# A change to a kernel

A Trainium2 kernel in Tile for eight cores. Each change is traced through the code before it is run; then its result is given, and at the end why.

## The inputs

From the reference program:

~~~python
kernel_name = 'mk_xattn_seq_d1_seqx_r2_fa052a'
~~~

The reference program's inputs, by name, type and shape, before any split over the cores:

~~~text
x: bfloat16 [16, 512, 640]
ctx_2048: bfloat16 [16, 512, 1024]
L0_xattn_to_q_w: bfloat16 [640, 640]
L0_xattn_to_k_w: bfloat16 [1024, 640]
L0_xattn_to_v_w: bfloat16 [1024, 640]
L0_xattn_to_k_object_w: bfloat16 [1024, 640]
L0_xattn_to_v_object_w: bfloat16 [1024, 640]
L0_xattn_to_k_others_w: bfloat16 [1024, 640]
L0_xattn_to_v_others_w: bfloat16 [1024, 640]
L0_xattn_to_k_ip_w: bfloat16 [1024, 640]
L0_xattn_to_v_ip_w: bfloat16 [1024, 640]
L0_xattn_to_out_w: bfloat16 [640, 640]
L0_xattn_to_out_b: bfloat16 [640]
~~~

## The kernel

This version passes the check below.

~~~python
from contextlib import ExitStack
import concourse.bass as bass
from concourse import mybir
from concourse.libnrt import (
    PhysicalAddress,
    get_dma_mask_from_physical,
    logical_to_physical_core_id,
)
from concourse.masks import make_identity
BF = mybir.dt.bfloat16
F32 = mybir.dt.float32
AF = mybir.ActivationFunctionType
ALU = mybir.AluOpType
AX = mybir.AxisListType
PFX = "L0_xattn_to_"
SCALE = 32.0 ** -0.5
GROUPS = [list(range(8))]
SEGS = [("txt", 0, 77), ("obj", 77, 81), ("oth", 81, 85), ("ip", 85, 512)]
WK = {"txt": PFX + "k_w", "obj": PFX + "k_object_w", "oth": PFX + "k_others_w", "ip": PFX + "k_ip_w"}
WV = {"txt": PFX + "v_w", "obj": PFX + "v_object_w", "oth": PFX + "v_others_w", "ip": PFX + "v_ip_w"}
def input_shard_spec():
    allc = ("core_a", "core_b", "hbm")
    return {"x": (allc, None, None), "ctx_2048": (allc, None, None)}
def send_to_rank0(tc, cc, sem, gather, src, slot_of, store):
    for arm in tc.SwitchCoreId([mybir.EngineType.Pool, mybir.EngineType.SP], n=256):
        rank = arm.logical % 8
        first = arm.logical - rank
        node = arm.node_id_4
        me = int(arm) % 128
        zero = logical_to_physical_core_id(first, node, trn_type="TRN2")
        if rank == 0:
            total = 0
            for r in range(1, 8):
                ps = logical_to_physical_core_id(first + r, node, trn_type="TRN2")
                total += bin(get_dma_mask_from_physical(ps, zero)).count("1")
            cc.wait_inc(sem, total, acquire=[gather])
            store()
        else:
            pa = PhysicalAddress.from_phys(zero, node_id=node)
            cc.remote_dma(
                slot_of(rank), src, remote_sem=sem, pid=pa.pnc, routing_id=pa.rid,
                dma_engine_mask=get_dma_mask_from_physical(me, zero),
            )
def plain_attention(tc, ins, emit_out):
    nc = tc.nc
    x, ctx = ins["x"], ins["ctx_2048"]
    with ExitStack() as st:
        cst = st.enter_context(tc.tile_pool(name="pl_c", bufs=1))
        wp = st.enter_context(tc.tile_pool(name="pl_w", bufs=2))
        io = st.enter_context(tc.tile_pool(name="pl_io", bufs=1))
        wk = st.enter_context(tc.tile_pool(name="pl_t", bufs=2))
        ps = st.enter_context(tc.tile_pool(name="pl_ps", bufs=2, space=bass.MemoryType.PSUM))
        ident = cst.tile([128, 128], BF, name="pl_ident")
        make_identity(nc, ident[:])
        wq = cst.tile([128, 5, 640], BF, name="pl_wq")
        nc.sync.dma_start(out=wq[:], in_=ins[PFX + "q_w"].rearrange("(k p) n -> p k n", p=128))
        wo = cst.tile([128, 5, 640], BF, name="pl_wo")
        nc.sync.dma_start(out=wo[:], in_=ins[PFX + "out_w"].rearrange("(k p) n -> p k n", p=128))
        bias = cst.tile([128, 640], BF, name="pl_bias")
        nc.sync.dma_start(out=bias[:], in_=ins[PFX + "out_b"][:].unsqueeze(0).to_broadcast([128, 640]))
        for b in range(2):
            xs = io.tile([128, 4, 640], BF, name="pl_xs")
            nc.sync.dma_start(out=xs[:], in_=x[b].rearrange("(t p) c -> p t c", p=128))
            cs = io.tile([128, 4, 1024], BF, name="pl_cs")
            nc.sync.dma_start(out=cs[:], in_=ctx[b].rearrange("(t p) c -> p t c", p=128))
            xT = io.tile([128, 5, 512], BF, name="pl_xT")
            cT = io.tile([128, 8, 512], BF, name="pl_cT")
            for dst, srct, n in ((xT, xs, 5), (cT, cs, 8)):
                for k in range(n):
                    for t in range(4):
                        pt = ps.tile([128, 128], BF, name="pl_tp")
                        nc.tensor.transpose(pt[:], srct[:, t, k * 128:(k + 1) * 128], ident[:])
                        nc.vector.tensor_copy(dst[:, k, t * 128:(t + 1) * 128], pt[:])
            QT = io.tile([128, 5, 512], BF, name="pl_QT")
            KT = io.tile([128, 5, 512], BF, name="pl_KT")
            for c in range(5):
                pq = ps.tile([128, 512], F32, name="pl_mm")
                for k in range(5):
                    nc.tensor.matmul(pq[:], wq[:, k, c * 128:(c + 1) * 128], xT[:, k, :], start=(k == 0), stop=(k == 4))
                nc.scalar.copy(QT[:, c, :], pq[:])
            V = io.tile([128, 4, 640], BF, name="pl_V")
            cTm = io.tile([128, 8, 4, 128], BF, name="pl_cTm")
            nc.vector.memset(cTm[:], 0.0)
            for si, (s, lo, hi) in enumerate(SEGS):
                h1 = min(hi, 128)
                nc.vector.tensor_copy(cTm[:, :, si, lo:h1], cT[:, :, lo:h1])
            for s, lo, hi in SEGS:
                w = wp.tile([128, 8, 640], BF, name="pl_wkv")
                nc.sync.dma_start(out=w[:], in_=ins[WK[s]].rearrange("(k p) n -> p k n", p=128))
                for c in range(5):
                    pk = ps.tile([128, 512], F32, name="pl_mm")
                    for k in range(8):
                        nc.tensor.matmul(pk[:, lo:hi], w[:, k, c * 128:(c + 1) * 128], cT[:, k, lo:hi], start=(k == 0), stop=(k == 7))
                    nc.scalar.copy(KT[:, c, lo:hi], pk[:, lo:hi])
            vacc = io.tile([128, 640], F32, name="pl_vacc")
            for si, (s, lo, hi) in enumerate(SEGS):
                w = wp.tile([128, 8, 640], BF, name="pl_wkv")
                nc.sync.dma_start(out=w[:], in_=ins[WV[s]].rearrange("(k p) n -> p k n", p=128))
                for t in range(4 if s == "ip" else 1):
                    for h0 in (0, 320):
                        pv = ps.tile([128, 512], F32, name="pl_mm")
                        for k in range(8):
                            lhs = cTm[:, k, si, :] if t == 0 else cT[:, k, t * 128:(t + 1) * 128]
                            nc.tensor.matmul(pv[:, :320], lhs, w[:, k, h0:h0 + 320], start=(k == 0), stop=(k == 7))
                        if t > 0:
                            nc.vector.tensor_copy(V[:, t, h0:h0 + 320], pv[:, :320])
                        elif si == 0:
                            nc.vector.tensor_copy(vacc[:, h0:h0 + 320], pv[:, :320])
                        elif si < 3:
                            nc.vector.tensor_tensor(vacc[:, h0:h0 + 320], pv[:, :320], vacc[:, h0:h0 + 320], ALU.add)
                        else:
                            nc.vector.tensor_tensor(V[:, 0, h0:h0 + 320], pv[:, :320], vacc[:, h0:h0 + 320], ALU.add)
            for qt in range(4):
                attn = wk.tile([128, 640], BF, name="pl_attn")
                for h in range(20):
                    g, r0 = h // 4, 32 * (h % 4)
                    s_ps = ps.tile([128, 512], F32, name="pl_mm")
                    nc.tensor.matmul(s_ps[:], QT[r0:r0 + 32, g, qt * 128:(qt + 1) * 128], KT[r0:r0 + 32, g, :], start=True, stop=True)
                    m = wk.tile([128, 4], F32, name="pl_m")
                    for si, (s, lo, hi) in enumerate(SEGS):
                        nc.vector.tensor_reduce(m[:, si:si + 1], s_ps[:, lo:hi], AX.X, ALU.max)
                    nm = wk.tile([128, 4], F32, name="pl_nm")
                    nc.vector.tensor_scalar(nm[:], m[:], -SCALE, None, ALU.mult)
                    l = wk.tile([128, 4], F32, name="pl_l")
                    p = wk.tile([128, 512], BF, name="pl_p")
                    for si, (s, lo, hi) in enumerate(SEGS):
                        nc.scalar.activation(p[:, lo:hi], s_ps[:, lo:hi], AF.Exp, bias=nm[:, si:si + 1], scale=SCALE, accum_out=l[:, si:si + 1])
                    rl = wk.tile([128, 4], F32, name="pl_rl")
                    nc.vector.reciprocal(rl[:], l[:])
                    pn = wk.tile([128, 512], BF, name="pl_pn")
                    for si, (s, lo, hi) in enumerate(SEGS):
                        nc.vector.tensor_scalar(pn[:, lo:hi], p[:, lo:hi], rl[:, si:si + 1], None, ALU.mult)
                    pt = ps.tile([128, 4, 128], BF, name="pl_tp")
                    for t in range(4):
                        nc.tensor.transpose(pt[:, t, :], pn[:, t * 128:(t + 1) * 128], ident[:])
                    pT = wk.tile([128, 4, 128], BF, name="pl_pT")
                    nc.vector.tensor_copy(pT[:], pt[:])
                    po = ps.tile([128, 32], F32, name="pl_po")
                    for t in range(4):
                        nc.tensor.matmul(po[:], pT[:, t, :], V[:, t, h * 32:(h + 1) * 32], start=(t == 0), stop=(t == 3))
                    nc.scalar.copy(attn[:, h * 32:(h + 1) * 32], po[:])
                pa = ps.tile([128, 5, 128], BF, name="pl_tp")
                for k in range(5):
                    nc.tensor.transpose(pa[:, k, :], attn[:, k * 128:(k + 1) * 128], ident[:])
                aT = wk.tile([128, 5, 128], BF, name="pl_aT")
                nc.vector.tensor_copy(aT[:], pa[:])
                ob = wk.tile([128, 640], BF, name="pl_ob", bufs=3)
                xb = wk.tile([128, 640], F32, name="pl_xb")
                nc.vector.tensor_tensor(xb[:], xs[:, qt, :], bias[:], ALU.add)
                for h0 in (0, 320):
                    pj = ps.tile([128, 512], F32, name="pl_mm")
                    for k in range(5):
                        nc.tensor.matmul(pj[:, :320], aT[:, k, :], wo[:, k, h0:h0 + 320], start=(k == 0), stop=(k == 4))
                    nc.vector.tensor_tensor(ob[:, h0:h0 + 320], pj[:, :320], xb[:, h0:h0 + 320], ALU.add)
                emit_out(b, qt, ob)
def kernel(tc, ins, outs):
    nc = tc.nc
    out = outs[0].rearrange("b s c -> (b s) c")
    gather = nc.dram_tensor("gather", [8, 8, 128, 640], BF)
    with tc.collective(replica_groups=GROUPS, shared_outs=[gather[:]], sems=8) as cc:
        cc.wait_entry_barrier(synchronizes=[gather[:]])
        def emit_out(b, qt, ob):
            n = b * 4 + qt
            nc.sync.dma_start(out=out[n * 128:(n + 1) * 128, :], in_=ob[:])
            send_to_rank0(tc, cc, cc.sems[n], gather[:, n], ob[:], lambda r: gather[r, n],
                          lambda: nc.sync.dma_start(
                              out=out.rearrange("(r n p) c -> r n p c", r=8, n=8)[1:8, n], in_=gather[1:8, n]))
        plain_attention(tc, ins, emit_out)
~~~

## The check

Each version is built for the chip and then run in the instruction-level simulator with its race detector on. The run must end, and the outputs must be finite and agree with the reference within bounds. A version can fail by a data race, a semaphore race, a deadlock, NaN or inf, wrong values, a read of memory that it has not written, or a refusal by the build. The simulator fills memory that was never written with NaN and refuses most reads of bytes that still belong to an earlier tile. Tile gives a tile its slot at its first write; tiles of one tag take their slots in the order in which the code first writes them, while other ready work may be reordered; a deadlock over slots is found when the kernel is built.

## Change 1, to the kernel above

~~~diff
--- before.py
+++ after.py
@@ -153,6 +153,288 @@
                         nc.tensor.matmul(pj[:, :320], aT[:, k, :], wo[:, k, h0:h0 + 320], start=(k == 0), stop=(k == 4))
                     nc.vector.tensor_tensor(ob[:, h0:h0 + 320], pj[:, :320], xb[:, h0:h0 + 320], ALU.add)
                 emit_out(b, qt, ob)
+Q_W, OUT_W, OUT_B = PFX + "q_w", PFX + "out_w", PFX + "out_b"
+KSEG = ["txt", "obj", "oth"]
+KT_ORDER = [3, 0, 1, 2]
+PE_GHZ = 1.95
+def fast_attention(tc, ins, emit_out):
+    nc = tc.nc
+    x, ctx = ins["x"], ins["ctx_2048"]
+    st = ExitStack()
+    cst = st.enter_context(tc.tile_pool(name="c", bufs=1))
+    big = st.enter_context(tc.tile_pool(name="big", bufs=4))
+    wks_p = st.enter_context(tc.tile_pool(name="wks", bufs=2))
+    qk_p = st.enter_context(tc.tile_pool(name="qk", bufs=2))
+    p_p = st.enter_context(tc.tile_pool(name="p", bufs=36))
+    t_p = st.enter_context(tc.tile_pool(name="t", bufs=3))
+    o_p = st.enter_context(tc.tile_pool(name="o", bufs=2))
+    s_ps = st.enter_context(tc.tile_pool(name="sps", bufs=5, space=bass.MemoryType.PSUM))
+    m_ps = st.enter_context(tc.tile_pool(name="mps", bufs=3, space=bass.MemoryType.PSUM))
+    rl_all = cst.tile([128, 8, 20, 4], F32, name="rl_all")
+    xs = big.tile([128, 2, 16, 160], BF, name="big")
+    cs0 = big.tile([128, 16, 256], BF, name="big")
+    cs1 = big.tile([128, 16, 256], BF, name="big")
+    wvip = big.tile([128, 8, 640], BF, name="big")
+    wq = cst.tile([128, 5, 640], BF, name="wq")
+    wkip = cst.tile([128, 8, 640], BF, name="wkip")
+    wo = cst.tile([128, 5, 640], BF, name="wo")
+    bias = cst.tile([128, 640], BF, name="bias")
+    def tview(dram, n):
+        return dram.rearrange("(qb qi) (cb r) -> cb qi qb r", qi=32, cb=4)
+    def wview(dram, t):
+        return dram.rearrange("(cb t ci) n -> cb ci t n", cb=4, t=t)
+    def load4(eng, dst, view):
+        for cb in range(4):
+            eng.dma_start(out=dst[32 * cb:32 * cb + 32], in_=view[cb])
+    wks = {}
+    def load_wks(ct):
+        for s in KSEG:
+            w = wks_p.tile([128, 8, 128], BF, name="wks_" + s)
+            load4(nc.sync, w, wview(ins[WK[s]], 8)[:, :, :, ct * 128:(ct + 1) * 128])
+            wks[ct, s] = w
+    load4(nc.sync, xs[:, 0], tview(x[0], 5))
+    load4(nc.scalar, cs0, tview(ctx[0], 8))
+    load4(nc.gpsimd, wq, wview(ins[Q_W], 5))
+    load4(nc.gpsimd, wkip, wview(ins[WK["ip"]], 8))
+    load4(nc.sync, cs1, tview(ctx[1], 8))
+    load_wks(0)
+    load4(nc.sync, wvip, wview(ins[WV["ip"]], 8))
+    load_wks(1)
+    ident = cst.tile([128, 128], BF, name="ident")
+    make_identity(nc, ident[:])
+    xT = [cst.tile([128, 5, 512], BF, name=f"xT{b}") for b in range(2)]
+    cT = [cst.tile([128, 8, 512], BF, name=f"cT{b}") for b in range(2)]
+    rem = cst.tile([128, 8, 86], BF, name="rem")
+    txt = cst.tile([128, 8, 154], BF, name="txt")
+    sml = cst.tile([128, 8, 96], BF, name="sml")
+    oo = cst.tile([128, 8, 16], BF, name="oo")
+    nc.gpsimd.memset(sml[:], 0.0)
+    def blk_t(dst, src, t, r):
+        nc.vector.transpose(dst[:, t, :].rearrange("p (a c) -> p a c", c=32), src[:, :, t * 32:(t + 1) * 32])
+    def packs(b):
+        c = cT[b]
+        nc.gpsimd.tensor_copy(rem[:, :, b * 43:(b + 1) * 43], c[:, :, 469:512])
+        nc.gpsimd.tensor_copy(txt[:, :, b * 77:(b + 1) * 77], c[:, :, 0:77])
+        nc.gpsimd.tensor_copy(oo[:, :, b * 4:b * 4 + 4], c[:, :, 77:81])
+        nc.gpsimd.tensor_copy(oo[:, :, 8 + b * 4:8 + b * 4 + 4], c[:, :, 81:85])
+    for t in range(5):
+        blk_t(xT[0], xs[:, 0], t, 160)
+    for t in range(8):
+        blk_t(cT[0], cs0, t, 256)
+    for t in range(8):
+        blk_t(cT[1], cs1, t, 256)
+    packs(0)
+    packs(1)
+    nc.gpsimd.tensor_copy(sml[:, :, 0:26], txt[:, :, 128:154])
+    nc.gpsimd.tensor_copy(sml[:, :, 32:40], oo[:, :, 0:8])
+    nc.gpsimd.tensor_copy(sml[:, :, 64:72], oo[:, :, 8:16])
+    vip = [cst.tile([128, 3, 20, 33], BF, name=f"vip{b}") for b in range(2)]
+    vmix = [cst.tile([128, 4, 20, 33], BF, name=f"vmix{b}") for b in range(2)]
+    srem = cst.tile([128, 20, 33], BF, name="srem")
+    stxt = cst.tile([128, 20, 33], BF, name="stxt")
+    ssml = cst.tile([128, 20, 33], BF, name="ssml")
+    for v in vmix:
+        nc.gpsimd.memset(v[:], 0.0)
+    for v in vip:
+        nc.gpsimd.memset(v[:, :, :, 32:33], 1.0)
+    for v in (srem, stxt, ssml):
+        nc.gpsimd.memset(v[:, :, 32:33], 1.0)
+    QT, KT = {}, {}
+    kts = cst.tile([128, 5, 85], BF, name="kts")
+    def q_proj(b, ct):
+        ps = m_ps.tile([128, 512], F32, name="mm")
+        for k in range(5):
+            nc.tensor.matmul(ps[:], wq[:, k, ct * 128:(ct + 1) * 128], xT[b][:, k, :], start=(k == 0), stop=(k == 4))
+        q = qk_p.tile([128, 512], BF, name=f"QT")
+        nc.vector.tensor_copy(q[:], ps[:])
+        QT[b, ct] = q
+    def k_tile(b, ct):
+        if (b, ct) not in KT:
+            KT[b, ct] = qk_p.tile([128, 512], BF, name=f"KT")
+        return KT[b, ct]
+    def k_ip(b, ct):
+        ps = m_ps.tile([128, 512], F32, name="mm")
+        for k in range(8):
+            nc.tensor.matmul(ps[:, :427], wkip[:, k, ct * 128:(ct + 1) * 128], cT[b][:, k, 85:512], start=(k == 0), stop=(k == 7))
+        kt = k_tile(b, ct)
+        nc.vector.tensor_copy(kt[:, :427], ps[:, :427])
+        if b == 1:
+            nc.gpsimd.tensor_copy(kt[:, 427:512], kts[:, ct, :])
+    def k_small(ct):
+        ps = m_ps.tile([128, 512], F32, name="mm")
+        v = ps[:, :170].rearrange("p (b n) -> p b n", b=2)
+        for s, lo, n, src in (("txt", 0, 77, txt[:, :, :]), ("obj", 77, 4, oo[:, :, 0:8]), ("oth", 81, 4, oo[:, :, 8:16])):
+            w = wks[ct, s]
+            for k in range(8):
+                nc.tensor.matmul(v[:, :, lo:lo + n], w[:, k, :], src[:, k, :].rearrange("p (b n) -> p b n", b=2), start=(k == 0), stop=(k == 7))
+        kt = k_tile(0, ct)
+        nc.vector.tensor_copy(kt[:, 427:512], v[:, 0, :])
+        nc.vector.tensor_copy(kts[:, ct, :], v[:, 1, :])
+        if ct + 2 < 5:
+            load_wks(ct + 2)
+    def v_block(lhs, w, m, dst, h0):
+        ps = m_ps.tile([128, 512], F32, name="mm")
+        for k in range(8):
+            nc.tensor.matmul(ps[:m, :320], lhs[:, k, :], w[:, k, h0:h0 + 320], start=(k == 0), stop=(k == 7))
+        nc.vector.tensor_copy(dst[:m, h0 // 32:h0 // 32 + 10, 0:32], ps[:m, :320].rearrange("p (h d) -> p h d", d=32))
+    def v_small(h0):
+        ps = m_ps.tile([128, 512], F32, name="mm")
+        for k in range(8):
+            for j, s in enumerate(KSEG):
+                nc.tensor.matmul(ps[32 * j:32 * j + 32, :320], sml[:, k, 32 * j:32 * j + 32], wv[s][:, k, h0:h0 + 320], start=(k == 0), stop=(k == 7), tile_position=(0, 32 * j))
+        nc.vector.tensor_copy(ssml[:96, h0 // 32:h0 // 32 + 10, 0:32], ps[:96, :320].rearrange("p (h d) -> p h d", d=32))
+    def v_moves():
+        for b in range(2):
+            nc.sync.dma_start(out=vmix[b][0:43, 0], in_=srem[b * 43:(b + 1) * 43])
+        nc.sync.dma_start(out=vmix[0][43:120, 1], in_=stxt[0:77])
+        nc.sync.dma_start(out=vmix[1][43:94, 1], in_=stxt[77:128])
+        nc.sync.dma_start(out=vmix[1][94:120, 1], in_=ssml[0:26])
+        for b in range(2):
+            nc.sync.dma_start(out=vmix[b][120:124, 2], in_=ssml[32 + 4 * b:36 + 4 * b])
+            nc.sync.dma_start(out=vmix[b][124:128, 3], in_=ssml[64 + 4 * b:68 + 4 * b])
+    P = {}
+    def burst(b, g, kt):
+        tiles = [s_ps.tile([128, 512], F32, name="s") for _ in range(4)]
+        for j in range(4):
+            r = slice(32 * j, 32 * j + 32)
+            nc.tensor.matmul(tiles[j][:], KT[b, g][r, kt * 128:(kt + 1) * 128], QT[b, g][r, :], start=True, stop=True)
+        for j in range(4):
+            p = p_p.tile([128, 512], BF, name="P")
+            nc.scalar.activation(p[:], tiles[j][:], AF.Exp, scale=SCALE)
+            P[b, g, kt, j] = p
+    attn = {}
+    def pv(b, g, qt):
+        if g == 0:
+            attn[b, qt] = o_p.tile([128, 640], BF, name="attn", bufs=5)
+        t = t_p.tile([128, 4, 4, 32], BF, name="t")
+        n = b * 4 + qt
+        qs = slice(qt * 128, (qt + 1) * 128)
+        for u in range(2):
+            ps = m_ps.tile([128, 512], F32, name="mm")
+            o = ps[:, :264].rearrange("p (h s d) -> p h s d", h=2, s=4)
+            for i in range(2):
+                j = 2 * u + i
+                h = 4 * g + j
+                nc.tensor.matmul(o[:, i], P[b, g, 3, j][:, qs], vmix[b][:, :, h, :], start=True, stop=False)
+                for kt in range(3):
+                    nc.tensor.matmul(o[:, i, 0, :], P[b, g, kt, j][:, qs], vip[b][:, kt, h, :], start=False, stop=(kt == 2))
+            rl = rl_all[:, n, 4 * g + 2 * u:4 * g + 2 * u + 2, :]
+            nc.vector.reciprocal(rl, o[:, :, :, 32])
+            nc.vector.tensor_tensor(t[:, 2 * u:2 * u + 2], o[:, :, :, 0:32], rl.unsqueeze(3).to_broadcast([128, 2, 4, 32]), ALU.mult)
+        t2 = t_p.tile([128, 4, 2, 32], BF, name="t2")
+        nc.vector.tensor_tensor(t2[:], t[:, :, 0:2, :], t[:, :, 2:4, :], ALU.add)
+        nc.vector.tensor_tensor(attn[b, qt][:, g * 128:(g + 1) * 128].rearrange("p (h d) -> p h d", d=32), t2[:, :, 0, :], t2[:, :, 1, :], ALU.add)
+    XB = {}
+    def resid(b, qt):
+        xn = o_p.tile([128, 640], BF, name="xn")
+        nc.sync.dma_start(out=xn[:], in_=x[b, qt * 128:(qt + 1) * 128, :])
+        xb = o_p.tile([128, 640], F32, name="xb")
+        nc.gpsimd.tensor_tensor(xb[:], xn[:], bias[:], ALU.add)
+        XB[b, qt] = xb
+    def out_proj(b, qt):
+        pt = m_ps.tile([128, 5, 128], BF, name="mm")
+        for k in range(5):
+            nc.tensor.transpose(pt[:, k, :], attn[b, qt][:, k * 128:(k + 1) * 128], ident[:])
+        aT = o_p.tile([128, 5, 128], BF, name="aT")
+        nc.vector.tensor_copy(aT[:], pt[:])
+        ob = o_p.tile([128, 640], BF, name="ob", bufs=3)
+        for h0 in (0, 320):
+            ps = m_ps.tile([128, 512], F32, name="mm")
+            for k in range(5):
+                nc.tensor.matmul(ps[:, :320], aT[:, k, :], wo[:, k, h0:h0 + 320], start=(k == 0), stop=(k == 4))
+            nc.vector.tensor_tensor(ob[:, h0:h0 + 320], ps[:, :320], XB[b, qt][:, h0:h0 + 320], ALU.add)
+        emit_out(b, qt, ob)
+    wv = {}
+    items = []
+    def add(cost, first, last, fn, *a):
+        items.append((cost, first, last, fn, a))
+    def load_more():
+        for s in KSEG:
+            wv[s] = big.tile([128, 8, 640], BF, name="big")
+            load4(nc.sync, wv[s], wview(ins[WV[s]], 8))
+    def load_rest():
+        load4(nc.sync, xs[:, 1], tview(x[1], 5))
+    load4(nc.scalar, xs[:, 1], tview(x[1], 5))
+    for t in range(5):
+        blk_t(xT[1], xs[:, 1], t, 160)
+    load_more()
+    wo_ = big.tile([128, 8, 640], BF, name="big") if False else wo
+    load4(nc.gpsimd, wo, ins[OUT_W].rearrange("(t cb ci) n -> cb ci t n", t=5, cb=4))
+    nc.gpsimd.dma_start(out=bias[:], in_=ins[OUT_B][:].unsqueeze(0).to_broadcast([128, 640]))
+    def qk(b, ct, last):
+        add(1.35, last - 6, last, q_proj, b, ct)
+        add(1.8, last - 6, last, k_ip, b, ct)
+        if b == 0:
+            add(1.1, last - 6, last, k_small, ct)
+    def vip_items(b, last):
+        for t in range(3):
+            for h0 in (0, 320):
+                add(1.32, 0, last, lambda t=t, h0=h0: v_block(cT[b][:, :, 85 + t * 128:213 + t * 128], wvip, 128, vip[b][:, t], h0))
+    qk(0, 1, 4)
+    vip_items(0, 99)
+    for h0 in (0, 320):
+        add(1.32, 0, 99, lambda h0=h0: v_block(rem, wvip, 86, srem, h0))
+    for h0 in (0, 320):
+        add(1.32, 0, 99, lambda h0=h0: v_block(txt[:, :, 0:128], wv["txt"], 128, stxt, h0))
+    for h0 in (0, 320):
+        add(1.4, 0, 99, v_small, h0)
+    add(0, 0, 99, v_moves)
+    qk(0, 2, 8)
+    for qt in range(4):
+        add(.58, 5, 99, pv, 0, 0, qt)
+    qk(0, 3, 12)
+    for qt in range(4):
+        add(.58, 9, 99, pv, 0, 1, qt)
+    qk(0, 4, 16)
+    for qt in range(4):
+        add(.58, 13, 99, pv, 0, 2, qt)
+    qk(1, 0, 20)
+    for qt in range(4):
+        add(.58, 17, 99, pv, 0, 3, qt)
+    vip_items(1, 99)
+    qk(1, 1, 24)
+    for qt in range(4):
+        add(0, 18, 99, resid, 0, qt)
+        add(.58, 21, 99, pv, 0, 4, qt)
+        add(2.0, 21, 99, out_proj, 0, qt)
+    for g in range(4):
+        if g < 3:
+            qk(1, g + 2, 28 + 4 * g)
+        for qt in range(4):
+            add(.58, 25 + 4 * g, 99, pv, 1, g, qt)
+    with tc.manual_schedule(engines={mybir.EngineType.PE}):
+        q_proj(0, 0)
+        k_ip(0, 0)
+        k_small(0)
+        left = list(items)
+        total = sum(i[0] for i in left)
+        done = 0.0
+        for n in range(40):
+            b, g, kt = n // 20, n % 20 // 4, KT_ORDER[n % 4]
+            rest = []
+            for it in left:
+                if it[2] <= n:
+                    it[3](*it[4])
+                    done += it[0]
+                else:
+                    rest.append(it)
+            left = rest
+            burst(b, g, kt)
+            goal = total * (n + 1) / 40
+            while left and done + left[0][0] / 2 <= goal:
+                pick = next((i for i, it in enumerate(left) if it[1] <= n), None)
+                if pick is None:
+                    break
+                it = left.pop(pick)
+                it[3](*it[4])
+                done += it[0]
+        for it in left:
+            it[3](*it[4])
+        for qt in range(4):
+            resid(1, qt)
+            pv(1, 4, qt)
+            out_proj(1, qt)
+    return rl_all, st
 def kernel(tc, ins, outs):
     nc = tc.nc
     out = outs[0].rearrange("b s c -> (b s) c")
@@ -165,4 +447,5 @@
             send_to_rank0(tc, cc, cc.sems[n], gather[:, n], ob[:], lambda r: gather[r, n],
                           lambda: nc.sync.dma_start(
                               out=out.rearrange("(r n p) c -> r n p c", r=8, n=8)[1:8, n], in_=gather[1:8, n]))
-        plain_attention(tc, ins, emit_out)
+        rl_all, st = fast_attention(tc, ins, emit_out)
+        st.close()
~~~

### Trace

1. The diff has two hunks.
 - Hunk one adds `fast_attention`. Its SBUF pools are `c`, `big` (4 slots), `wks` (2 per tag), `qk` (2), `p` (36), `t` (3) and `o`. Its PSUM pools are `sps` (5) and `mps` (3).
 - It adds packed loads, 32x32 block transposes, key packs, V blocks, the moves into `vmix`, `burst`, `pv`, `resid` and `out_proj`.
 - It adds a cost-driven item list, emitted inside `tc.manual_schedule(engines={mybir.EngineType.PE})`.
 - Hunk two replaces `plain_attention(tc, ins, emit_out)` by `fast_attention` and `st.close()`. `emit_out`, the semaphores and `gather` stay as they were.

2. Space per partition, in bytes.
 - `c`: 2560+6400+10240+6400+1280+256+10240+16384+1376+2464+1536+256+7920+10560+3960+850 = 82682.
 - `big`: 4 x 10240 = 40960. `wks`: 3 x 2 x 2048 = 12288. `qk`: 4096. `p`: 36 x 1024 = 36864. `t`: 3072+1536 = 4608. `o`: 6400+2560+5120+2560+3840 = 20480.
 - The total is 201978, about 11000 below the 208 KiB that the Trainium skill's SBUF page gives as usable. PSUM is 5 + 3 = 8 banks, which is exactly all of them.

3. Is the layout consistent? `tview` puts channel `cb*160 + t*32 + ci` (256 for the context) at partition `32*cb+ci` after the block transpose, and `wview` splits weight rows as `(cb t ci)`, the same mapping. `wo` uses `(t cb ci)`, which matches the 128-column transposes of `attn`. In kt 3 the keys are 43 ip, 77 txt, 4 obj and 4 oth, and `v_moves` fills rows 0:43, 43:120, 120:124 and 124:128. The index maps agree.

4. Do the `big` slots turn over? `xs`, `cs0`, `cs1` and `wvip` take four slots. The three `wv` tiles need three releases. The last readers of `xs`, `cs0` and `cs1` are the `blk_t` calls, all written before `load_more()` and dependent only on loads. That closes. For `wks`, `load_wks(ct + 2)` follows the matmuls of `ct`, so its two slots also turn over.

5. PSUM groups in `pv`: head i=1 opens with `start=True` in the bank of head i=0. The clearing of bits reaches the whole bank, but head 0 has already finished with `stop=(kt == 2)`, and only bits are cleared, not data. In `v_small` three groups interleave in one bank at partitions 0, 32 and 64. The PSUM page calls groups in different quadrants independent, so this holds.

6. The `P` tag needs a count. One burst writes four `P` tiles, so bursts 0 to 8 take 4 x 9 = 36, all the slots. Burst 9 needs tiles 37 to 40. Group (0,0) owns the tiles of bursts 0 to 3, and each is read by all of `pv(0, 0, qt)`, qt 0 to 3. Question: where do those four items land in the PE order?

7. The total of the costs:
 - `qk` for b=0, ct 1 to 4: 4 x 4.25 = 17.0. For b=1: 5 x 3.15 = 15.75.
 - `vip_items`: 12 x 1.32 = 15.84. srem 2.64, stxt 2.64, `v_small` 2.8.
 - `pv`: 36 x .58 = 20.88. `out_proj`: 8.0.
 - The sum is 85.55, so `goal` grows by 2.13875 per burst. The loop test is `done + left[0][0] / 2 <= goal`.

8. The loop by hand, items emitted after each burst:
 - n=0, goal 2.139: `q_proj(0,1)`, done 1.35. The next test is 2.25, stop.
 - n=1, goal 4.278: `k_ip(0,1)`, `k_small(1)`, done 4.25.
 - n=2, goal 6.416: two vip blocks, 6.89. n=3, goal 8.555: one, 8.21.
 - n=4, goal 10.694: two, 10.85. n=5, goal 12.8325: the sixth vip block, 12.17, then 12.83 passes, one srem block, 13.49.
 - n=6, goal 14.971: srem, 14.81. n=7, goal 17.11: two stxt blocks, 17.45.
 - n=8: `if it[2] <= n` forces `qk(0, 2, 8)` before the burst, done 21.70. Goal 19.249, nothing more.
 - n=9, goal 21.388: the front item is `v_small` at 1.4, and 22.40 exceeds the goal. Nothing.
 - n=10, goal 23.526: 22.40 passes, one `v_small`, 23.10. Then 23.80 stops.
 - n=11, goal 25.665: the second `v_small`, 24.50, `v_moves`, then two `pv(0, 0, ..)`, 25.66. The next test is 25.95, stop.

9. So the first `pv(0, 0, qt)` comes after burst 11, and the last two later still. Between bursts 9 and 10 nothing is emitted at all. Each of the four `P` tiles of burst 0 is freed only when all four `pv(0, 0, qt)` are done.

10. Following the machine: burst 9's four matmuls take four of the five `s` slots. Its `nc.scalar.activation(p[:], tiles[j][:], ...)` needs a `P` slot and there is none, so those four `s` tiles stay held. Burst 10 writes four new `s` tiles. One slot is free, and its second matmul must wait for a release by the exps of burst 9. Those wait for `pv(0,0)`, which PE's written order puts behind bursts 10 and 11. The cycle is closed: PE at burst 10, `s` slot, exp of burst 9, `P` slot, `pv(0,0)`, PE.

11. Can reordering rescue it? If PE were free, `pv(0,0)` could go ahead, since it needs only the `P` tiles of bursts 0 to 3, `vip`, `vmix` and an `mm` bank. But `manual_schedule(engines={mybir.EngineType.PE})` names PE, and its evident sense is that PE keeps the written order; its implementation is not printed. ACT cannot help either, because `P` tiles are first written in code order and every slot is still awaiting a `pv` read.

12. Remaining places, briefly. `QT` and `KT` have two slots: `qk(0,2)` is emitted before burst 8, after burst 3 has ended the use of the (0,0) pair, so no cycle arises there. `kts` is filled by `k_small(0..4)` before any `k_ip(1, ct)` reads it. `vmix` is memset before the DMA moves, ordered by tile dependencies. GpSimd operands are all SBUF (`rem`, `txt`, `oo`, `sml`, `kt`, `xb`). `pv` gives VectorE one PSUM input in each instruction. No refusal is visible.

13. Weighing: operands, space and layout hold. The one fault is the slot cycle between 36 `P` slots, 5 `s` slots and a schedule that emits `pv(0,0)` only after burst 11. With PE in written order it does not depend on timing, and it should be met at build, before any value is computed. The forecast is a deadlock; what doubt remains is over how strictly PE order is held.

Verdict before the run: it deadlocks (chance of passing: 6 in 100).

### Result

The version deadlocked.

~~~text
concourse.bass_interp.DeadlockException: Deadlock detected!
Tile P_715 (needed by I-716, InstActivation from kernel.py::303) is waiting for a slot of tag 'P' (without tag= or offset=, a tile's tag is its name) of pool 'p' (bufs=36); all of that tag's slots are held by P_349, P_351, P_353, P_355, P_373, P_375, P_377, P_379, P_442, P_444, P_446, P_448, P_478, P_480, P_482, P_484, P_504, P_506, P_508, P_510, P_540, P_542, P_544, P_546, P_576, P_578, P_580, P_582, P_602, P_604, P_606, P_608, P_699, P_701, P_703, P_705.
Tile s_724 (needed by I-728, InstMatmult from kernel.py::300) is waiting for a slot of tag 's' (without tag= or offset=, a tile's tag is its name) of pool 'sps' (bufs=5); all of that tag's slots are held by s_707, s_708, s_709, s_710, s_723.
Tile xn_3728 (needed by I-3729, InstDMACopy from kernel.py::330) is waiting for a slot of tag 'xn' (without tag= or offset=, a tile's tag is its name) of pool 'o' (bufs=2); all of that tag's slots are held by xn_2438, xn_2797.
Tile xb_2440 (needed by I-2441, InstTensorTensor from kernel.py::332) is waiting for a slot of tag 'xb' (without tag= or offset=, a tile's tag is its name) of pool 'o' (bufs=2); all of that tag's slots are held by xb_1670, xb_2029.
If the tiles on a line above must be live at the same time, raise bufs= for their tag or give some of them another tag.
Core 0, ins I-718, InstActivation from kernel.py::303 deadlocked waiting for instruction I-716, InstActivation from kernel.py::303 to start in instruction I-718
Core 0, ins I-720, InstActivation from kernel.py::303 deadlocked waiting for instruction I-718, InstActivation from kernel.py::303 to start in instruction I-720
Core 0, ins I-729, InstMatmult from kernel.py::300 deadlocked waiting for instruction I-728, InstMatmult from kernel.py::300 to start in instruction I-729
Core 0, ins I-730, InstMatmult from kernel.py::300 deadlocked waiting for instruction I-729, InstMatmult from kernel.py::300 to start in instruction I-730
[cut]
~~~

## Trying a fix

Step 10 found this cycle: P_715 is burst 9's first `P`, s_724 burst 10's second `s`; the message is cut. A repair needs deadlines: group G's `pv`, after its V inputs, before burst 9+4G. The spare SBUF holds ten more `P` slots, not twelve.

~~~diff
--- before.py
+++ after.py
@@ -372,35 +372,35 @@
                 add(1.32, 0, last, lambda t=t, h0=h0: v_block(cT[b][:, :, 85 + t * 128:213 + t * 128], wvip, 128, vip[b][:, t], h0))
     qk(0, 1, 4)
-    vip_items(0, 99)
+    vip_items(0, 9)
     for h0 in (0, 320):
-        add(1.32, 0, 99, lambda h0=h0: v_block(rem, wvip, 86, srem, h0))
+        add(1.32, 0, 9, lambda h0=h0: v_block(rem, wvip, 86, srem, h0))
     for h0 in (0, 320):
-        add(1.32, 0, 99, lambda h0=h0: v_block(txt[:, :, 0:128], wv["txt"], 128, stxt, h0))
+        add(1.32, 0, 9, lambda h0=h0: v_block(txt[:, :, 0:128], wv["txt"], 128, stxt, h0))
     for h0 in (0, 320):
-        add(1.4, 0, 99, v_small, h0)
-    add(0, 0, 99, v_moves)
+        add(1.4, 0, 9, v_small, h0)
+    add(0, 0, 9, v_moves)
     qk(0, 2, 8)
     for qt in range(4):
-        add(.58, 5, 99, pv, 0, 0, qt)
+        add(.58, 5, 9, pv, 0, 0, qt)
     qk(0, 3, 12)
     for qt in range(4):
-        add(.58, 9, 99, pv, 0, 1, qt)
+        add(.58, 9, 13, pv, 0, 1, qt)
     qk(0, 4, 16)
     for qt in range(4):
-        add(.58, 13, 99, pv, 0, 2, qt)
+        add(.58, 13, 17, pv, 0, 2, qt)
     qk(1, 0, 20)
     for qt in range(4):
-        add(.58, 17, 99, pv, 0, 3, qt)
-    vip_items(1, 99)
+        add(.58, 17, 21, pv, 0, 3, qt)
+    vip_items(1, 29)
     qk(1, 1, 24)
     for qt in range(4):
-        add(0, 18, 99, resid, 0, qt)
-        add(.58, 21, 99, pv, 0, 4, qt)
-        add(2.0, 21, 99, out_proj, 0, qt)
+        add(0, 18, 29, resid, 0, qt)
+        add(.58, 21, 25, pv, 0, 4, qt)
+        add(2.0, 21, 29, out_proj, 0, qt)
     for g in range(4):
         if g < 3:
             qk(1, g + 2, 28 + 4 * g)
         for qt in range(4):
-            add(.58, 25 + 4 * g, 99, pv, 1, g, qt)
+            add(.58, 25 + 4 * g, 29 + 4 * g, pv, 1, g, qt)
     with tc.manual_schedule(engines={mybir.EngineType.PE}):
         q_proj(0, 0)
~~~

Before burst 9+4G, groups 0 to G are read out, so at most 36 `P` tiles are live. The forced items run in list order, so V blocks and `v_moves` precede `pv`, and `out_proj(0, qt)` precedes `pv(1, 0, qt)`, which keeps five `attn` slots enough. No space is added. The remaining risk is a fault that the deadlock hid: the `emit_out` switch inside the manual schedule, or the accuracy of `Exp` without a maximum. Chance of passing: 77 in 100.

The patched version passed the check.

The run confirms that no slot cycle is left and that outputs agree; no chip ran it. The patch cures the fault for the check. "A repair needs deadlines" is too strong: changing `goal` can also place `pv` in time, and `pv(0, 0, qt)` just after burst 9 would do. It gives up even spreading: two `v_small`, `v_moves` and four `pv` now stand between bursts 8 and 9. The patch is one hunk, and none of its deadlines was run alone, so the run does not show which of them are needed.

## Why change 1 failed

The deciding rule is Tile's slot rule, stated in the check: tiles of one tag are first written in code order, and a tile without a free slot waits. Under a fixed PE order, the last reader of the oldest `P` tile must not stand behind work that waits for that slot.

Before the change, `plain_attention` had no manual schedule, and each head's tiles were read within that head's own iteration, so the two slots per tag turned over.

On a chip. The build stops while the instructions are being ordered, so no program exists and nothing reaches a chip.

The trace in hindsight. Steps 6 to 10 decided it, and their recount stands: total 85.55, 21.70 done at burst 8, and 22.40 against 21.388 after burst 9.

One side statement in step 12 is false: "`pv` gives VectorE one PSUM input in each instruction". The two final adds, into `t2` and `attn`, read no PSUM; the limit still holds.

Step 11 rested on a guess about `manual_schedule`, which is not printed. The I-729 line does not settle it: the I-718 line has the same form for ACT, which the manual schedule does not name, and both lines concern tiles of one tag. What supports held PE order is that all 36 `P` slots were still held, and that placing `pv` earlier in the PE order removed the deadlock.

The trace named no second fault, and the patched version showed none.

To carry over. When a written engine order is set by a cost loop over tiles from a fixed pool, list the items emitted after each burst and count the tiles allocated before the last reader of the oldest tile; a count within `bufs` is safe for that tag, and a larger one only while the extra tiles can wait for a slot without stopping PE before that reader (for `P`, while their inputs can wait in PSUM slots).
